# A change to a kernel

A Trainium2 kernel in raw Bass for eight cores. Each change is traced through the code before it is run; then its result is given, and at the end why.

## The inputs

The reference program's inputs, by name, type and shape, before any split over the cores:

~~~text
x: float32 [32, 64, 256]
ctx_512: float32 [32, 64, 64]
L0_attn_q_w: float32 [256, 256]
L0_attn_q_b: float32 [256]
L0_attn_k_w: float32 [256, 256]
L0_attn_k_b: float32 [256]
L0_attn_v_w: float32 [256, 256]
L0_attn_v_b: float32 [256]
L0_attn_o_w: float32 [256, 256]
L0_attn_o_b: float32 [256]
L0_xattn_q_norm_w: float32 [256]
L0_xattn_k_norm_w: float32 [64]
L0_xattn_w_out: float32 [256, 256]
L0_ffn_Wq: float32 [256, 256]
L0_ffn_Wk: float32 [256, 256]
L0_ffn_Wv: float32 [256, 256]
L0_ffn_Wo: float32 [256, 256]
L0_ffn_w_ln1: float32 [256]
L0_ffn_w_ln2: float32 [256]
L0_ffn_Wr: float32 [8, 256]
L0_ffn_Wg: float32 [8, 512, 256]
L0_ffn_Wu: float32 [8, 512, 256]
L0_ffn_Wd: float32 [8, 256, 512]
L1_attn_w_qkv: float32 [384, 256]
L1_attn_b_qkv: float32 [384]
L1_attn_w_out: float32 [256, 256]
L1_attn_b_out: float32 [256]
L1_xattn_Wq: float32 [2048, 256]
L1_xattn_w_kc_q: float32 [16, 128, 192]
L1_xattn_w_kc_kv: float32 [16, 128, 64]
L1_xattn_W_qr: float32 [16, 192, 64]
L1_xattn_W_kr: float32 [16, 64, 64]
L1_xattn_Wo: float32 [256, 2048]
L1_ffn_weight_up: float32 [1024, 256]
L1_ffn_weight_down: float32 [256, 1024]
L1_ffn_norm_weight: float32 [256]
L1_ffn_gamma: float32 [256]
~~~

## The kernel

This version passes the check below. Parts that the changes do not touch are left out, as marked.

~~~python
from collections import namedtuple
from contextlib import ExitStack
import numpy as np
import concourse.bass as bass
from concourse import mybir
ALU = mybir.AluOpType
ACT = mybir.ActivationFunctionType
AX = mybir.AxisListType
F32 = mybir.dt.float32
BF16 = mybir.dt.bfloat16
F32R = mybir.dt.float32r
U32 = mybir.dt.uint32
# ... lines 13 to 19 left out
E, I = 8, 512
# ... lines 21 to 78 left out
    def __init__(self, sem, base=0):
        self.sem, self.base = sem, base
# ... lines 81 to 86 left out
def wait_done(eng, sem, unit, times=1):
    eng.wait_ge(sem.sem, sem.base + (unit + 1) * times)
def wait_freed(eng, sem, unit, back, times=1):
# ... lines 90 to 94 left out
def decoder(nc, dram, out):
    with ExitStack() as ctx:
# ... lines 97 to 418 left out
        SOFT = ("rope qk_t xq kst qk_psum v_psum q k kbd vbd scored maxed subbed exped summed inv normed pt0 pt1 ptc0 ptc1 "
                "av avt avT avT1 o xb routed lg zero xw amax gam inv_gam q1 q2 part down own_y x_high")
        UNIT_STEPS = "scored maxed subbed exped summed inv normed pt0 pt1 ptc0 ptc1 av avt avT".split()
        soft_sems = signals_of("soft", SOFT + " " + POST)
        counted = {n: 0 for n in (SOFT + " " + POST).split()}
        def soft(kind, drop, **k):
            signals = {}
            for n in counted:
# ... lines 427 to 430 left out
                if kind == "latent" and n in ("maxed", "subbed", "exped", "summed", "inv", "normed"):
# ... lines 432 to 450 left out
        latent = soft("latent", "xn avt x_high rope xq kbd qk_psum v_psum xb ss ms rr xo routed lg xtr xe xt_stored " + QUANT, scale=1.0,
                      next_eps=1e-6, v_ahead=None, transposes=False)
        ffn = soft("ffn", only("xw amax gam inv_gam q1 q2 xo xtr xe scored exped pt0 pt1 ptc0 ptc1 part down o y stats aggr "
# ... lines 454 to 556 left out
        def soft_pe(L):
# ... lines 558 to 631 left out
            def turn(i, k):
# ... lines 633 to 638 left out
                if L.kind != "latent":
                    wait_done(pe, s.exped, u)
                for half, copied, full in ((0, s.ptc0, s.pt0), (1, s.ptc1, s.pt1)):
                    if L.kind == "latent":
                        pe.wait_ge(s.normed.sem, s.normed.base + 2 * u + half + 1)
# ... lines 644 to 660 left out
            def values(i, k):
                u, us, p, slot, a_unit = at(L, i, k)
                wait_freed(pe, s.normed, u, 1)
# ... lines 664 to 678 left out
            def turn_heads(i, k):
# ... lines 680 to 685 left out
                wait_done(pe, s.normed, u)
# ... lines 687 to 730 left out
        def soft_act(L):
# ... lines 732 to 768 left out
            def exponent(i, k):
                u, us, p, slot, a = at(L, i, k)
                wait_done(act, s.subbed, u)
                act.activation(sd[:, us], sd[:, us], ACT.Exp, scale=L.scale).then_inc(s.exped.sem, 1)
# ... lines 773 to 789 left out
                    wait_freed(act, s.o, p, 2)
                bank, wide = TURNED[L.kind]
                act.activation(avT[:, us, 0:wide // P], ps[:, bank, 0:wide].rearrange("p (a t) -> p a t", t=P), ACT.Copy).then_inc(s.avT.sem, 1)
            def copy_logits(i, k):
                u, us, p, slot, a = at(L, i, k)
                wait_done(act, s.routed, p)
                act.activation(logits[:, p, :], ps[:, 5, 0:E], ACT.Copy).then_inc(s.lg.sem, 1)
            g = L.lags
            stages = [(spread_v, g.values_in)] if L.kind == "self0" else []
            stages += [(copy_pt, g.turn)] + (fold_stage(fold_act, 0) if L.kind == "self1" else [])
            stages += [(copy_av, g.out)]
            stages += ([(copy_logits, g.route)] if L.router else []) + ([(square, g.out + 1)] if not L.norm else [])
            stages += [(copy_xt, g.turn_x)] if L.transposes else []
            if L.kind == "cross":
                stages += [(lambda i, k: k or ternary_sum_act(0), g.scores), (lambda i, k: k or split_high_act(0, 0), g.scores),
                           (lambda i, k: k and split_high_act(0, 1), g.out)]
            stages += [(exponent, g.scores)]
            if L.kind == "self0":
                stages += [(lambda i, k: k or ternary_sum_act(1), g.project)]
            stages += [(copy_qkv, g.project)] if L.kind != "self1" else []
            if L.kind == "self1":
                stages = [(copy_qkv, g.project)] + stages
            run(act, L, stages + (fold_stage(fold_act, 1) if L.kind == "self1" else []))
        def latent_act():
            s, act = latent.s, nc.scalar
            def exponent(p, c):
                act.wait_ge(s.subbed.sem, s.subbed.base + 2 * p + c + 1)
                own = sd[:, p, c * 512:(c + 1) * 512]
                act.activation(own, own, ACT.Exp, scale=latent.scale).then_inc(s.exped.sem, 1)
            def copy_pt(p, c):
                wait_done(act, (s.pt0, s.pt1)[c], p)
                if p:
                    act.wait_ge(s.av.sem, s.av.base + 2 * p - 1 + c)
                act.activation(pT[:, 4 * c:4 * c + 4], ps[:, 2 + c, :].rearrange("p (n t) -> p n t", n=4),
                               ACT.Copy).then_inc((s.ptc0, s.ptc1)[c].sem, 1)
            def copy_av(p, c):
                act.wait_ge(s.av.sem, s.av.base + 2 * p + c + 1)
                act.activation(c_parts[p][:, 0, 4 * c:4 * c + 4], ps[:, VALUE_BANKS[p][c], :].rearrange("p (n t) -> p n t", n=4),
                               ACT.Copy).then_inc((s.avT, s.avT1)[c].sem, 1)
            exponent(0, 0)
            exponent(0, 1)
            copy_pt(0, 0)
            exponent(1, 0)
            copy_pt(0, 1)
            exponent(1, 1)
            copy_av(0, 0)
            copy_av(0, 1)
            for step in (copy_pt, copy_av):
                for c in range(2):
                    step(1, c)
        def latent_dve():
            s, dve = latent.s, nc.vector
            def below_top(p, c):
                if c == 0:
                    wait_done(dve, s.scored, p)
                scored = score_banks(latent, p)[:, c].rearrange("p (n t) -> p n t", t=64)
                high = scores_max[:, p, 8 * c:8 * c + 8]
                dve.tensor_reduce(high, scored, AX.X, ALU.max).then_inc(s.maxed.sem, 1)
                dve.wait_ge(s.maxed.sem, s.maxed.base + 2 * p + c + 1)
                dve.tensor_tensor(sd[:, p, c * 512:(c + 1) * 512].rearrange("p (n t) -> p n t", t=64), scored,
                                  high[:, :, None].broadcast_to([P, 8, 64]), ALU.subtract).then_inc(s.subbed.sem, 1)
            def inverse_sum(p, c):
                n = 2 * p + c + 1
                dve.wait_ge(s.exped.sem, s.exped.base + n)
                own = slice(8 * c, 8 * c + 8)
                dve.tensor_reduce(scores_sum[:, p, own], sd[:, p, c * 512:(c + 1) * 512].rearrange("p (n t) -> p n t", t=64), AX.X,
                                  ALU.add).then_inc(s.summed.sem, 1)
                dve.wait_ge(s.summed.sem, s.summed.base + n)
                dve.reciprocal(scores_inv[:, p, own], scores_sum[:, p, own]).then_inc(s.inv.sem, 1)
            def low_part(p):
                for half, copied in enumerate((s.avT, s.avT1)):
                    wait_done(dve, copied, p)
                    dve.tensor_tensor(c_parts[p][:, 1, 4 * half:4 * half + 4],
                                      ps[:, VALUE_BANKS[p][half], :].rearrange("p (n t) -> p n t", n=4),
                                      c_parts[p][:, 0, 4 * half:4 * half + 4].bitcast(F32), ALU.subtract).then_inc(c_low.sem, 1)
            def add(p):
                dve_add_residual(latent, None, p, p, p, ps[:, out_bank(latent, p), 0:D], s.o)
                dve_norm_stats(latent, p, p)
                ffn_weigh(p, p)
            for c in range(2):
# ... lines 870 to 876 stand in the diff
                inverse_sum(1, c)
                latent_scale(dve, 1, c)
            low_part(0)
            low_part(1)
            add(0)
            ffn_quantize(0, 0, 0)
            add(1)
        def latent_scale(eng, p, c):
            s = latent.s
            eng.wait_ge(s.inv.sem, s.inv.base + 2 * p + c + 1)
            pr = sd[:, p, c * 512:(c + 1) * 512].rearrange("p (n t) -> p n t", t=64)
            eng.tensor_tensor(pr, pr, scores_inv[:, p, 8 * c:8 * c + 8, None].broadcast_to([P, 8, 64]),
                              ALU.mult).then_inc(s.normed.sem, 1)
        def soft_dve(L):
            s, dve = L.s, nc.vector
            def bank(u):
                return score_banks(L, u).rearrange("p c (n t) -> p c n t", t=64)
            def top(i, k):
                u, us, p, slot, a = at(L, i, k)
                wait_done(dve, s.scored, u)
                dve.tensor_reduce(scores_max[:, us].rearrange("p (c n) -> p c n", c=2), bank(u), AX.X, ALU.max).then_inc(s.maxed.sem, 1)
            def below_top(i, k):
                u, us, p, slot, a = at(L, i, k)
                wait_done(dve, s.maxed, u)
                wait_freed(dve, s.pt1, u, 2)
                dve.tensor_tensor(sd[:, us].rearrange("p (c n t) -> p c n t", c=2, t=64), bank(u),
                                  scores_max[:, us].rearrange("p (c n) -> p c n", c=2)[:, :, :, None].broadcast_to([P, 2, 8, 64]), ALU.subtract).then_inc(s.subbed.sem, 1)
            def divide_heads(i, k):
                u, us, p, slot, a = at(L, i, k)
                wait_done(dve, s.av, u)
                out_heads, width = head_sums(L)
                inv = scores_inv[:, us].rearrange("p (m x) -> p m x", x=2)
                dve.reciprocal(inv, out_heads[:, :, width - 2:width]).then_inc(s.inv.sem, 1)
                wait_done(dve, s.inv, u)
                wait_freed(dve, s.avt, u, 2)
                d = width // 2 - 1
                dst = head_out[:, us, 0:16 * d].rearrange("p (m x d) -> p m x d", x=2, d=d)
                dve.tensor_tensor(dst, out_heads[:, :, 0:2 * d].rearrange("p m (x d) -> p m x d", x=2),
                                  inv[:, :, :, None].broadcast_to([P, 8, 2, d]), ALU.mult).then_inc(s.normed.sem, 1)
            def rotate_q(i, k):
                u, us, p, slot, a = at(L, i, k)
                wait_done(dve, lin.s.xo, p)
                dve.wait_ge(prep.s.rope_w.sem, 3)
                xr, part2 = kbd[:, slot, 512:768], kbd[:, slot, 768:1024]
                halves_of = lambda t: t.rearrange("p a (n x d) -> p a n x d", x=2, d=8)
                two = lambda t: t.rearrange("p (a c) -> p a c", a=2)
                x_of = XT[:, :, p * P:(p + 1) * P]
                for x in range(2):
                    dve.tensor_tensor(halves_of(two(part2))[:, :, :, x], halves_of(x_of)[:, :, :, 1 - x],
                                      halves_of(two(rope_w[:, 1]))[:, :, :, x], ALU.mult).then_inc(s.rope.sem, 1)
                dve.tensor_tensor(two(xr), x_of, two(rope_w[:, 0]), ALU.mult).then_inc(s.rope.sem, 1)
                wait_done(dve, s.rope, p, 3)
                by_tile = lambda t: t.rearrange("p (g c a d) -> p a c g d", g=4, c=2, a=2)
                for m in range(2):
                    ins = dve.tensor_tensor(xq[:, slot, m * P:(m + 1) * P].rearrange("p (c g d) -> p c g d", c=2, g=4),
                                            by_tile(xr)[:, m], by_tile(part2)[:, m], ALU.add)
                ins.then_inc(s.xq.sem, 1)
            def spread_k(i, k):
                u, us, p, slot, a = at(L, i, k)
                wait_done(dve, s.qk_psum, p)
                mask = T.mask_g4[:, None, :, None].broadcast_to([P, 2, 4, 64])
                for m in range(2):
                    dst = kbd[:, slot, m * 512:(m + 1) * 512].rearrange("p (b g t) -> p b g t", b=2, g=4)
                    keys = ps[:, k_bank(L, p), 256 + m * P:256 + (m + 1) * P].rearrange("p (b t) -> p b t", b=2)[:, :, None, :]
                    ins = dve.tensor_tensor(dst, keys.broadcast_to([P, 2, 4, 64]), mask, ALU.mult)
                ins.then_inc(s.kbd.sem, 1)
            def copy_pt(i, k):
                u, us, p, slot, a = at(L, i, k)
                wait_done(dve, s.pt1, u)
                wait_freed(dve, s.av, u, 1, 2 if L.kind == "latent" else 1)
                dve.tensor_copy(pT[:, 4:8], ps[:, 3, :].rearrange("p (n t) -> p n t", n=4)).then_inc(s.ptc1.sem, 1)
            def spread_v(i, k):
                u, us, p, slot, a = at(L, i, k)
                if a:
                    return
                wait_done(dve, s.v_psum, p)
                wait_done(dve, s.zero, 1)
                wait_freed(dve, s.av, p, 2, 2)
                for b in range(2):
                    rb = slice(64 * b, 64 * b + 64)
                    for x in range(2):
                        rx = slice(64 * x, 64 * x + 64)
# ... lines 959 to 1505 left out
        def ffn_act():
# ... lines 1507 to 1511 left out
            def gate(p, slot, quad):
# ... lines 1513 to 1517 left out
                ins.then_inc(s.exped.sem, 1)
# ... lines 1519 to 1583 left out
        def ffn_pe():
# ... lines 1585 to 1595 left out
            def up(p, slot, quad):
                wait_freed(pe, s.exped, p, 1)
                if p:
                    keep_warm(0, 2)
                wait_done(pe, s.xe, p)
                for n in range(2):
                    for kc in range(KC):
                        mm = pe.matmul(ps[:, n, :], xq_t[:, slot, kc], up_q[:, kc * HID + n * 512:kc * HID + (n + 1) * 512],
                                       start=kc == 0, stop=kc == 1)
                mm.then_inc(s.scored.sem, 1)
            def turn(p, slot, quad):
                if p == 0:
                    keep_warm(2, 8)
                wait_done(pe, s.exped, p)
                for half, full in ((0, s.pt0), (1, s.pt1)):
                    if not (isinstance(p, int) and p < 1):
                        pe.wait_ge(s.ptc1.sem, s.ptc1.base + 2 * p - 1 + half)
                    for n in range(4):
                        mm = pe.transpose(ps[:, 2 + half, n * P:(n + 1) * P], sd[:, slot, (4 * half + n) * P:(4 * half + n + 1) * P],
                                          T.ident)
                    mm.then_inc(full.sem, 1)
            def down(p, slot, quad):
                wait_freed(pe, s.y, p, 1)
                if p:
                    keep_warm(7, 8)
                wait_done(pe, s.ptc1, p, 2)
                for n in range(8):
                    for x in range(2):
                        mm = pe.matmul(ps[:, 7, 0:D], ffn_pT[:, slot, x, n], down_q[:, n * D:(n + 1) * D],
                                       start=n + x == 0, stop=n + x == 8)
                mm.then_inc(s.o.sem, 1)
            run_ffn((turn_x, 0), (up, 0), (turn, 0), (turn_x, 1), (up, 1), (down, 0), (turn, 1), (down, 1))
        block = ctx.enter_context(nc.Block())
        @block.sync
        def _(sp):
            x_rows, x_cols = dram["x"].rearrange("(t p) c -> p t c", p=P), dram["x_t"].rearrange("p (k t) -> p k t", k=KC)
            sp.dma_start(XT[:, :, :], x_cols).then_inc(ld.xt0.sem, 16)
            sp.dma_start(big[:, 0:1536], dram["early"][:, 0:1536]).then_inc(ld.early0.sem, 16)
            sp.dma_start(ctx_tok[:, :, :], dram["ctx"].rearrange("(t p) c -> p t c", p=P)).then_inc(ld.ctx.sem, 16)
            sp.dma_start(tables[:, :], dram["tables"]).then_inc(ld.tables.sem, 16)
            sp.dma_start(small[:, :], dram["small"]).then_inc(ld.small.sem, 16)
            sp.dma_start(X[:, :, :], x_rows).then_inc(ld.x0.sem, 16)
            sp.dma_start(big[:, 1536:4624], dram["early"][:, 1536:]).then_inc(ld.early.sem, 16)
            sp.dma_start(mid[:, 5120:5632], dram["causal"]).then_inc(ld.causal.sem, 16)
            sp.dma_start(raw[0], dram["experts"][0]).then_inc(ld.expert0.sem, 16)
            sp.dma_start(raw[1], dram["experts"][1]).then_inc(ld.expert1.sem, 16)
            sp.dma_start(l1a_all[:, 0:A_O], dram["l1a"][:, 0:A_O]).then_inc(ld.l1a.sem, 16)
            out_w = dram["l1a"][:, A_O:A_WIDE].rearrange("(g j) (a c n) -> a c g j n", j=32, a=2, c=2)
            for a in range(2):
                for c in range(2):
                    sp.dma_start(l1a_all[64 * c:64 * c + 64, A_O + a * D:A_O + (a + 1) * D], out_w[a, c, :, 0:16]).then_inc(ld.l1a.sem, 16)
            sp.dma_start(ffn_raw, dram["ffn"]).then_inc(ld.ffn.sem, 16)
            for e in range(2, E):
                wait_parts(sp, e - 2)
                sp.dma_start(raw[e % 2], dram["experts"][e]).then_inc((ld.expert0, ld.expert1)[e % 2].sem, 16)
            sp.wait_ge(tern.down.sem, 1)
            sp.dma_start(big[:, 12288:], dram["latent"][:, 12288:]).then_inc(ld.latent_q.sem, 16)
            wait_parts(sp, E - 2)
            sp.dma_start(big[:, 4096:7168], dram["latent"][:, 4096:7168]).then_inc(ld.latent_kq.sem, 16)
            sp.wait_ge(moe.down.sem, PAIRS * E)
            sp.dma_start(big[:, 7168:12288], dram["latent"][:, 7168:12288]).then_inc(ld.latent_o.sem, 16)
            sp.dma_start(big[:, 0:4096], dram["latent"][:, 0:4096]).then_inc(ld.latent_s.sem, 16)
            y = out.rearrange("(t p) c -> p t c", p=P)
            for p in range(PAIRS):
                wait_done(sp, ffn.s.x_stored, p)
                sp.dma_start(y[:, p], X[:, p, :]).then_inc(stored.y.sem, 16)
            sp.wait_ge(stored.y.sem, 16 * PAIRS)
        @block.gpsimd
        def _(pool):
            pool.memset(ones[:, :], 1.0).then_inc(setup.ones.sem, 1)
            pool.memset(tst[:, 6:7], ROUND).then_inc(setup.ones.sem, 1)
            pool.memset(tst[:, 7:8], -ROUND).then_inc(setup.ones.sem, 1)
            lin_pool()
            soft_pool(cross)
            wait_sublayer(pool, cross)
            soft_pool(causal_self)
            wait_sublayer(pool, causal_self)
            latent_keys_pool()
            moe_pool()
            pool.wait_ge(moe.acc.sem, PAIRS * E)
            norm_pool()
            pool.wait_ge(norm.xe.sem, norm.xe.base + PAIRS // 2)
            soft_pool(grouped)
# ... lines 1679 to 1684 stand in the diff
        def _(pe):
            lin_pe()
            pe.wait_ge(ld.early.sem, 16)
            pe.wait_ge(setup.causal.sem, 1)
            pe.wait_ge(setup.ident.sem, 1)
            soft_pe(cross)
            soft_pe(causal_self)
            ternary_total_pe()
            wait_sublayer(pe, causal_self)
            moe_pe()
            pe.wait_ge(moe.acc.sem, PAIRS * E)
            norm_pe()
            latent_keys_pe()
            pe.wait_ge(norm.xe.sem, norm.xe.base + PAIRS // 2)
            pe.wait_ge(ld.l1a.sem, 80)
            soft_pe(grouped)
            query_pe()
            soft_pe(latent)
            ffn_pe()
        @block.scalar
        def _(act):
            lin_act()
            soft_act(cross)
            soft_act(causal_self)
            wait_sublayer(act, causal_self)
            route_act()
            moe_act()
            act.wait_ge(moe.acc.sem, PAIRS * E)
            norm_act()
            latent_keys_act()
            soft_act(grouped)
            latent_values_act()
            query_act()
            latent_act()
            ffn_act()
        @block.vector
        def _(dve):
            cross_keys_dve()
            lin_dve()
            soft_dve(cross)
            dve.wait_ge(cross.s.vbd.sem, PAIRS)
            rotate_kv_dve()
            for n in range(2):
                split_low(dve, moe.w_low, 0, n)
            soft_dve(causal_self)
            ternary_mean_dve()
            wait_sublayer(dve, causal_self)
            route_dve()
            dve.wait_ge(moe.cw.sem, 1)
            moe_dve()
            dve.wait_ge(moe.acc.sem, PAIRS * E)
            norm_dve()
            dve.wait_ge(norm.xe.sem, norm.xe.base + PAIRS // 2)
            soft_dve(grouped)
            query_dve()
            latent_dve()
            ffn_dve()
def halves(w):
    return w.reshape(-1, P, w.shape[1]).transpose(1, 0, 2).reshape(P, -1)
def columns(v):
    return v.reshape(-1, P).T
def rows(v):
    return np.broadcast_to(v[None, :], (P, v.shape[0]))
def pack(parts, widths):
    return np.ascontiguousarray(np.concatenate([parts[n].reshape(P, w) for n, w in widths], 1))
def top64(a):
    return np.concatenate([a, np.zeros_like(a)], 0)
def layouts(i):
    small = {
        "l0_qb": columns(i["L0_attn_q_b"]), "l0_kvb": rows(np.concatenate([i["L0_attn_k_b"], i["L0_attn_v_b"]])),
        "l0_ob": rows(i["L0_attn_o_b"]), "x_qnw": rows(i["L0_xattn_q_norm_w"]), "x_knw": rows(i["L0_xattn_k_norm_w"]),
        "ln1": columns(i["L0_ffn_w_ln1"]), "ln2": columns(i["L0_ffn_w_ln2"]),
        "l1_ob": rows(i["L1_attn_b_out"]), "f_nw": rows(i["L1_ffn_norm_weight"]), "f_gamma": rows(i["L1_ffn_gamma"]),
    }
    w_qkv, b_qkv = i["L1_attn_w_qkv"], i["L1_attn_b_qkv"]
    acgd = np.arange(D).reshape(8, 2, 2, 8).transpose(1, 2, 0, 3).reshape(-1)
    small["l1_qb"] = columns(b_qkv[:D][acgd])
    small["l1_kb"] = np.concatenate([b_qkv[D:D + 64]] * 2)[:, None]
    small["l1_vb"] = rows(b_qkv[D + 64:])
    xo = i["L0_xattn_w_out"].T.reshape(4, 2, 2, 16, D).transpose(2, 1, 0, 3, 4).reshape(D, D)
# ... lines 1765 to 1774 left out
    latent = {"wq": i["L1_xattn_Wq"].reshape(H1, P, D).transpose(1, 0, 2), "wkcq": i["L1_xattn_w_kc_q"].transpose(1, 0, 2),
              "wqr": top64(wqr), "wkr": top64(i["L1_xattn_W_kr"].transpose(2, 0, 1).reshape(KV, -1)),
              "wkckv": i["L1_xattn_w_kc_kv"].transpose(1, 0, 2), "wo": halves(i["L1_xattn_Wo"].T)}
# ... lines 1778 to 1801 left out
~~~

## The check

Each version is built for the chip and then run in the instruction-level simulator with its race detector on. The run must end, and the outputs must be finite and agree with the reference within bounds. A version can fail by a data race, a semaphore race, a deadlock, NaN or inf, wrong values, a read of memory that it has not written, or a refusal by the build. The simulator fills memory that was never written with NaN and refuses most reads of bytes that still belong to an earlier tile. The race detector takes semaphore waits and drains, with what follows from them, as order. Queue order serves between TensorE's matmuls and transposes, except in the row-tile case below; on another engine it does not order a compute instruction's write after an earlier compute instruction's read, whatever the distance. It also counts as data races, when nothing orders them, two engines on one PSUM bank and 32-partition quadrant, reads included; two matmuls from different row tiles of one tiling mode into one bank and quadrant; and two Pool instructions in which different Q7 cores both read or both write the same 16 partitions, the cores being counted from each operand's start partition. A wait on an engine's compute instruction covers its earlier compute instructions. Most reads of SBUF or PSUM bytes last written under another tensor's name are refused, padding included.

## Change 1, to the kernel above

~~~diff
--- before.py
+++ after.py
@@ -870,7 +870,6 @@
                 below_top(0, c)
             for c in range(2):
                 inverse_sum(0, c)
-                latent_scale(dve, 0, c)
             below_top(1, 0)
             below_top(1, 1)
             for c in range(2):
@@ -1679,6 +1678,9 @@
             wait_sublayer(pool, grouped)
             pool.memset(wk.vbd, 0.0).then_inc(latent.s.zero.sem, 1)
             query_pool()
+            for c in range(2):
+                pool.wait_ge(latent.s.exped.sem, latent.s.exped.base + c + 1)
+                latent_scale(pool, 0, c)
             soft_pool(latent)
             ffn_pool()
         @block.tensor
~~~

### Trace

1. The diff, hunk by hunk.
 - Hunk 1 (`latent_dve`): `latent_scale(dve, 0, c)` goes for c = 0, 1. DVE keeps `inverse_sum(0, c)` and later `inverse_sum(1, c)` plus `latent_scale(dve, 1, c)`. Touched: `sd[:, 0, 0:1024]`, `scores_inv[:, 0, 0:16]`, semaphores `inv` and `normed`.
 - Hunk 2 (Pool block): after `query_pool()` and before `soft_pool(latent)`, Pool waits for `exped` at base + 1 and base + 2, and runs `latent_scale(pool, 0, c)`. The same bytes and the same `normed` semaphore are used from another engine.

2. Are the operands legal on Pool? `eng.tensor_tensor(pr, pr, scores_inv[...].broadcast_to([P, 8, 64]), ALU.mult)` reads and writes `sd` and reads `scores_inv`. `sd` feeds `pe.transpose` as an operand, so it is in SBUF; `scores_inv` has the same indexing as other on-chip work tensors, though its declaration is left out. No `ps` operand appears, so the ban on PSUM for GpSimd is not touched. Both instructions start at partition 0 and cover 128 partitions, so each Q7 core stays on its own 16 partitions.

3. Does Pool read finished data? For c = 0, ACT's `exponent(0, 0)` raises `exped` to 1, and Pool waits for 1. `latent_scale` then waits for `inv` at base + 1, which DVE's `reciprocal` raises after waiting for `summed`, so the `tensor_reduce` read of `sd[:, 0, 0:512]` has ended before Pool overwrites it. For c = 1 the values are `exped` 2 and `inv` 2, with columns 512:1024. These reads and overwrites are ordered.

4. Can the moved Pool work hang? Pool now holds back `soft_pool(latent)` until `exped` is 2 and `inv` is 2. Those need `scored` for p = 0, and hence whatever feeds the scores. The body of `soft_pool` is left out, so whether it feeds the first scores is not visible. The latent list drops `xq`, `kbd`, `qk_psum` and `v_psum`, and `query_pool()` still comes earlier. No cycle shows in printed lines.

5. Who raises `normed` now? Before, DVE raised it four times in program order: (0,0), (0,1), (1,0), (1,1). Now Pool makes the first two and DVE the last two. PE waits in `turn`: `pe.wait_ge(s.normed.sem, s.normed.base + 2 * u + half + 1)`, that is 1, 2, 3, 4 over the four halves. The question is whether DVE's (1,0) increment is held behind both of Pool's.

6. Trace DVE (1,0) backwards. It needs `inv` 3, from `inverse_sum(1, 0)`, which waits for `exped` 3. ACT's order is `exponent(0, 0)`, `exponent(0, 1)`, `copy_pt(0, 0)`, `exponent(1, 0)`, `copy_pt(0, 1)`. So `exped` 3 follows `copy_pt(0, 0)`, which waits for `pt0`, which PE raises after `normed` reached 1. Initially only Pool (0,0) can supply that 1, so the first wait is sound.

7. Is Pool (0,1) also behind that chain? `copy_pt(0, 1)`, which needs `pt1` and thus `normed` 2, stands after `exponent(1, 0)` on ACT. `below_top(1, c)` has only the `scored` and `maxed` waits. DVE has no printed wait on Pool's second product. Hence after Pool (0,0) two branches run free: Pool (0,1), and PE half 0, ACT copy, ACT exponent, DVE sum, reciprocal, scale (1,0).

8. Consequence at the PE wait for 2: it can be met by Pool (0,0) plus Pool (0,1), or by Pool (0,0) plus DVE (1,0). In the second case PE transposes `sd[:, 0, 512:1024]` while Pool is still scaling it. The long branch probably finishes later in time, since Pool (0,1) is one pass over 512 columns, but timing is not an ordering edge. The Trainium skill's architecture page says the engines run in parallel and synchronize only through semaphores; the shared count is the sole link here.

9. Remaining waits. For 3, PE has already passed 2; the count 3 could be Pool, Pool, DVE (1,0), and DVE (1,1) sits behind `exped` 4, after `copy_pt(0, 1)`, which needs a count of 2. The total is still four, so later semaphore bases do not shift.

10. Ranking. The wait for `normed` at base + 2 has two unordered increments from Pool and DVE that can satisfy it; this is structural on every schedule. A data race on `sd` is its possible effect, and needs the unlikely interleaving. A hang through `soft_pool` rests on unseen lines. The forecast is a semaphore race on `normed`.

Verdict before the run: it fails with a semaphore race (chance of passing: 8 in 100).

### Result

The version failed with a semaphore race.

~~~text
SemaphoreRace: DVE (I-3491) increments semaphore 169:soft_normed from 10 to 11 and is not ordered after PE (I-2017)'s wait for it >= 10, which can be met by Pool (I-284) (incremented it to 10) and also by this update: on hardware the wait may pass after either.
~~~

## Trying a fix

Steps 7 and 8 found it: PE's wait for 10 on `soft_normed` is base + 2, and DVE's 10 to 11 is `latent_scale(dve, 1, 0)`. DVE must wait for both Pool increments first; ordering after the counted increments suffices, so PE needs no change.

~~~diff
--- before.py
+++ after.py
@@ -873,4 +873,5 @@
             below_top(1, 0)
             below_top(1, 1)
+            dve.wait_ge(s.normed.sem, s.normed.base + 2)
             for c in range(2):
                 inverse_sum(1, c)
~~~

Both DVE increments now follow both Pool increments, so only Pool can meet PE's waits for base + 1 and base + 2. No count changes. The new wait cannot close a cycle in printed lines: Pool needs `exped` 2 and `inv` 2, both supplied before the wait without PE's transposes. The remaining risk is a hidden fault in `query_pool` or `soft_pool(latent)`, whose bodies are left out; it is judged small. Chance of passing: 90 in 100.

The patched version passed the check.

The run confirms the forecast: race gone, no second fault, no hang from the left-out Pool bodies; the patched version was not run on a chip. The patch cures the fault and keeps the move to Pool. It orders slightly more than the fault asks for: `inverse_sum(1, 0)` also waits, though only `latent_scale(dve, 1, 0)` needed it. "DVE must wait for both Pool increments first" is too strong: DVE's increment ordered behind PE's wait for base + 2 would also be safe.

## Why change 1 failed

The deciding rule comes from the detector: an increment that a wait did not count, but by which the wait can also be met, is safe only when it is ordered after that wait or after the increments that the wait counted. Before the change, DVE made all four `normed` increments in program order, which gave the second of these orders. After it, DVE's increment in `latent_scale(dve, 1, 0)` is ordered after Pool's first increment only, and neither after Pool's second nor after PE's wait for base + 2.

A chip could be harmed: the Trainium skill's architecture page gives engines no order except semaphores, so PE could transpose `sd[:, 0, 512:1024]` while Pool still scales it. How often was not measured.

The trace in hindsight. The trace's forecast was right. Steps 6 to 8 decided it, and they hold.

Step 4 rested on the left-out `soft_pool` body. The patched version keeps Pool's products before `soft_pool(latent)` and passes, which settles the doubt about a hang. Step 8's "probably finishes later in time" was a guess. The message agrees with it for the simulated run, where Pool makes its second increment before DVE's first, but no run on a chip is shown. The possible effect on `sd` that steps 8 and 10 name is removed in the patched version by the new DVE wait.

To carry over. When some of the increments of a counting semaphore move to another engine, check for each waited value that the increments meant for later values are ordered behind those meant for it, or behind the wait itself. A chain through the first half's wait does not cover the second half.
